# A change to a kernel

A Trainium2 kernel in raw Bass. Each change is traced through the code before it is run; then its result is given, and at the end why.

## The inputs

From the reference program:

~~~python
kernel_name = 'mk_conv_attn_hybrid_d4_conv_nchw256_r4_ad93f4'
~~~

The reference program's inputs, by name, type and shape:

~~~text
x: float32 [8, 64, 16, 16]
L0_conv_w_qkv: float32 [192, 64, 1, 1]
L0_conv_w_dw: float32 [192, 1, 5, 5]
L0_conv_w_pw: float32 [192, 8, 1, 1]
L0_conv_w_proj: float32 [64, 128, 1, 1]
L0_conv_bn_gamma: float32 [64]
L0_conv_bn_beta: float32 [64]
L0_conv_bn_mean: float32 [64]
L0_conv_bn_var: float32 [64]
L1_conv_weight: float32 [64, 64, 3, 3]
L2_attn_Wcq: float32 [64, 24]
L2_attn_q_norm_w: float32 [24]
L2_attn_Wq_nope: float32 [24, 512]
L2_attn_Wq_rope: float32 [24, 256]
L2_attn_Wckv: float32 [64, 32]
L2_attn_kv_norm_w: float32 [32]
L2_attn_Wk_nope: float32 [32, 512]
L2_attn_Wv: float32 [32, 512]
L2_attn_Wk_rope: float32 [64, 16]
L2_attn_W_imp: float32 [64, 1]
L2_attn_Wsel_k: float32 [64, 768]
L2_attn_Wsel_v: float32 [64, 512]
L2_attn_Wwin_k: float32 [64, 768]
L2_attn_Wwin_v: float32 [64, 512]
L2_attn_Wgate: float32 [64, 3]
L2_attn_Wproj: float32 [512, 64]
L2_ffn_router_w: float32 [8, 64]
L2_ffn_w1: float32 [8, 64, 64]
L2_ffn_b1: float32 [8, 64]
L2_ffn_w2: float32 [8, 64, 64]
L2_ffn_b2: float32 [8, 64]
L3_attn_w_qkv: float32 [64, 384]
L3_attn_w_out: float32 [128, 64]
L3_attn_b_out: float32 [64]
L3_ffn_Wr: float32 [64, 8]
L3_ffn_br: float32 [8]
L3_ffn_W1: float32 [8, 64, 128]
L3_ffn_b1: float32 [8, 128]
L3_ffn_W2: float32 [8, 128, 64]
L3_ffn_b2: float32 [8, 64]
L3_ffn_gamma: float32 [64]
L3_ffn_beta: float32 [64]
~~~

## The kernel

This version passes the check below. Parts that the changes do not touch are left out, as marked.

~~~python
from contextlib import ExitStack
import numpy as np
import concourse.bass as bass
from concourse import mybir
ALU = mybir.AluOpType
ACT = mybir.ActivationFunctionType
AX = mybir.AxisListType
F32 = mybir.dt.float32
BF16 = mybir.dt.bfloat16
P = 128
B, C, H, W = 8, 64, 16, 16
T = H * W
NT = T // P
PITCH = 20
HEADS, NOPE, ROPE, VDIM = 16, 32, 16, 32
CQ, CKV = 24, 32
HD = NOPE + ROPE
KEEP, WINDOW = 128, 32
NEG = -1.0e9
E, DE = 8, 64
FF = 128
BR = 3
HB = HEADS * BR
HALF = HEADS // 2
ROW = 64
WIDE = 7 * P
BAND = P + WINDOW
SCALE = 1.0 / float(np.sqrt(np.float32(HD)))
PAIRS5 = [(0, dy, dx) for dy in range(5) for dx in (0, 2)] + [(1, 0, 4), (1, 2, 4), (0, 4, 4)]
PAIRS3 = [(0, dy, 0) for dy in range(3)] + [(1, 0, 2), (0, 2, 2)]
def second_tap(pair, size):
    copy, dy, dx = pair
    dy, dx = (dy, dx + 1) if copy == 0 else (dy + 1, dx)
    return (dy, dx) if dy < size and dx < size else None
PREP = dict(dw_kv=26, dw_q=26, wi_kv=64, wi_q=64, pw_kv=128, pw_q=64, conv1=5 * 64,
            wkn_t=HEADS * CKV)
EARLY = dict(pairmean=128, w_q0=64, w_kv0=128, proj0=128, bn=4, blk8=128, ident=128)
LATE = dict(nw=1, w_v1=512, w_v=512, w_p=4 * 64,
# ... lines 39 to 42 left out
FINAL = dict(f1=E * FF, fb1=E, f2=E * C, fb2=C, gamma=C, beta=C)
MASKS = dict(identb=128, causal_s=128, band_s=128, band_s1=BAND, causal_t=128, band_t=128, band_t0=BAND)
def offsets(table):
    at, out = 0, {}
    for name, n in table.items():
        out[name] = (at, n)
        at += n
    return out, at
def build(nc, x_in, prep_in, early_in, late_in, masks_in, final_in, y_out):
    ctx = ExitStack()
    with ctx:
        def sb(name, shape, dt=F32):
            return ctx.enter_context(nc.sbuf_tensor(name, shape, dt))
        sems = {}
        def S(name):
            if name not in sems:
                sems[name] = ctx.enter_context(nc.semaphore("s_" + name))
            return sems[name]
# ... lines 61 to 65 left out
        late = sb("late", [P, late_n])
        masks = sb("masks", [P, mn], BF16)
        po, pn = offsets(PREP)
        fo, fn = offsets(FINAL)
        pr = sb("pr", [P, 2, 2, 1856])
        kq = sb("kq", [P, HALF, WIDE])
        toks = sb("toks", [P, 7, HEADS, ROW])
        prep = pr[:, 1, :, :].rearrange("p a n -> p (a n)")[:, 0:pn]
        masks32 = kq[:, :, :].rearrange("p k n -> p (k n)")[:, 0:mn]
        final = toks[:, :, :, :].rearrange("p s h d -> p (s h d)")[:, 0:fn]
        def cst(name):
            for table, tile in ((eo, early), (lo, late), (mo, masks), (po, prep), (fo, final)):
                if name in table:
                    a, n = table[name]
                    return tile[:, a:a + n]
        ident, identb = cst("ident"), cst("identb")
        w_p = cst("w_p").rearrange("p (g m) -> p g m", g=4)
        w1 = cst("w1").rearrange("p (g m) -> p g m", g=4)
        w2 = cst("w2").rearrange("p (g m) -> p g m", g=4)
        f1 = cst("f1").rearrange("p (e m) -> p e m", e=E)
        f2 = cst("f2").rearrange("p (e m) -> p e m", e=E)
        ties = cst("ties").rearrange("p (t m) -> p t m", t=NT)
        first8 = cst("first8").rearrange("p (e j) -> p e j", e=E)
        conv1 = cst("conv1").rearrange("p (n m) -> p n m", n=len(PAIRS3))
        dw_kv, dw_q = cst("dw_kv"), cst("dw_q")
        wkn_t = cst("wkn_t").rearrange("p (h m) -> p h m", h=HEADS)
        w_v1, w_v = cst("w_v1"), cst("w_v")
        max_b = masks[:, P:P + 2 * P + BAND]
        score_b = masks32[:, P + 2 * P + BAND:P + 4 * P + 2 * BAND]
        keep = sb("keep", [P, 2 * P + BAND])
        w_sm = sb("w_sm", [P, 84])
        w_cn = sb("w_cn", [P, 2, HALF * HD])
        w_k = sb("w_k", [P, 2, HALF * HD])
        w_kn = sb("w_kn", [P, HEADS * NOPE])
        qtab = kq[:, :, :].rearrange("p k n -> p (k n)")[:, mn:mn + T]
        ropec = sb("ropec", [P, NT, 8])
        ropes = sb("ropes", [P, NT, 2, HALF, 8])
        wc_kv = sb("wc_kv", [P, 13, P])
        wc_q = sb("wc_q", [P, 13, C])
        bin1 = sb("bin1", [P, 5, C])
        binn = sb("binn", [P, 5, C])
        bnc = sb("bnc", [P, 4])
        half = sb("half", [P, 1])
        onesk = sb("onesk", [P, BR, 32])
        meank = sb("meank", [P, P])
# ... lines 111 to 163 left out
        scale_out = nc.dram_tensor("branch_scale", (P, T), F32, kind="Internal").ap()
# ... lines 165 to 192 left out
        YE = 4 * T
# ... lines 194 to 208 left out
        own = prf[:, at + 2 * B * 32 + 32:at + 2 * B * 32 + 36]
# ... lines 210 to 217 left out
        def bank(name, banks=1):
            return ctx.enter_context(nc.psum_tensor(name, [P, 512] if banks == 1 else [P, banks, 512], F32))
        ring, heads = bank("ring", 2), bank("heads", 2)
        PV = bank("pv")
        wide = [ring[:, 0, :], ring[:, 1, :], heads[:, 0, :], heads[:, 1, :]]
        SA, SB_, SC = bank("side_a"), bank("side_b"), bank("side_c")
        def half_window(up, i, dy, dx):
            return img[i][:, dy + up * H // 2:dy + (up + 1) * H // 2, dx:dx + W]
        def window(i, dy, dx):
            return img[i][:, dy:dy + H, dx:dx + W]
        PAIRS = HEADS // 2
        PARTS = 2 * PAIRS
        VALUES = ("v1", "vs", "vw")
        PROJECTED = [(kind, half_) for half_ in range(2) for kind in ("q", "w", "k1", "s")]
        ROTATED = [(kind, half_) for half_ in range(2) for kind in ("q", "w", "s")]
        SLOT = dict(k1=0, w=2, s=4, q=5)
        K1, KW, KS, Q = 0, 2 * P, 4 * P, 5 * P
        ROUNDS = 16
        FINALS = 16 * 11
        VALUE_AT = {2: "v1", 3: "vs", 4: "vw"}
        PROJECT_AT = {8 * half_ + 4 + i: (kind, half_) for half_ in range(2) for i, kind in
                      enumerate(("q", "w", "k1", "s"))}
        TURN_AT = [2 * k + 8 for k in range(PAIRS)]
        MAX_AT = {"A": [2 * k + 9 for k in range(PAIRS)], "B": [2 * k + 10 for k in range(PAIRS)]}
        BACK_AT = [2 * k + 11 for k in range(PAIRS)]
        SUM_AT = [4 * g + 4 for g in range(4)]
        WEIGH_AT = [4 * g + 5 + i for g in range(4) for i in range(BR)]
        FRONT_SLOTS = dict(
            PE=(1, 2, 3, 4, 7, 9, 13, 15, 18, 19, 21, 23, 26, 27, 28, 30),
            DVE=(0, 1, 2, 4, 7, 9, 13, 15, 16, 18, 19, 20, 23, 24, 26, 27, 28, 29, 30),
            ACT=(4, 23, 27, 30),
            POOL=(1, 15, 19, 22),
        )
        BACK_SLOTS = dict(
            PE=(9, 10, 11, 12, 14, 20, 21, 27, 28, 29, 31),
            DVE=(9, 10, 11, 12, 13, 14, 16, 18, 19, 21, 22, 26, 27, 28, 29, 30, 31),
            ACT=(10, 11, 12, 20, 21, 31),
            POOL=(9, 14, 17, 20, 29),
        )
        ORDER = ('filled', 'scored', 'early', 'maxed', 'late', 'turned', 'weighed')
        BEFORE_OUT, BY_DVE = 2, 3
        AHEAD_AT = dict(
            PE=(0, 0, 0, 2, 2, 2, 4, 4, 4, 6, 8, 8, 8, 9, 11, 12, 12, 14, 15, 15, 17, 20, 21, 21, 21, 21, 21, 22, 24, 25, 26, 33, 33, 35, 35, 35, 37, 38, 39, 41),
            ACT=(0, 2, 2, 2, 2, 2, 4, 4, 8, 8, 9, 12, 12, 12, 14, 15, 15, 17, 20, 21, 21, 21, 21, 21, 23, 24, 25, 26, 33, 33, 35, 35, 35, 37, 38, 39, 41),
            DVE=(0, 0, 2, 4, 6, 8, 8, 12, 20, 21, 33, 33),
        )
        FRONT_AT = [ROUNDS * n for n in range(B)]
        HEADS_AT = [ROUNDS * n + ROUNDS for n in range(B)]
        REST_AT = [ROUNDS * n + 3 * ROUNDS for n in range(B)]
        TIMES = range(REST_AT[-1] + ROUNDS)
        def turns(n, t):
            r = t - HEADS_AT[n]
            return [(kind, table.index(r)) for kind, table in (("F", BACK_AT), ("T", TURN_AT)) if r in table]
        def fills(n, t):
            r = t - HEADS_AT[n]
            out = [("V", VALUES.index(VALUE_AT[r - ROUNDS]))] if r - ROUNDS in VALUE_AT else []
            return out + ([("H", PROJECTED.index(PROJECT_AT[r]))] if r in PROJECT_AT else [])
        def maxima_of(n, t):
            r = t - HEADS_AT[n]
            return [(kind, MAX_AT[kind].index(r)) for kind in ("B", "A") if r in MAX_AT[kind]]
        def scores_of(n, t):
            r = t - HEADS_AT[n] - ROUNDS
            return [r] if 0 <= r < ROUNDS else []
        def sums(n, t):
            r = t - HEADS_AT[n] - ROUNDS
            return [SUM_AT.index(r)] if r in SUM_AT else []
        def weighs(n, t):
            r = t - HEADS_AT[n] - ROUNDS
            return [WEIGH_AT.index(r)] if r in WEIGH_AT else []
        def each(units, t):
            return [(n, unit) for n in range(B) for unit in units(n, t)]
        ring_users, heads_users = [], []
# ... lines 290 to 299 left out
        def user_before(users, user):
            i = users.index(user)
            return users[i - 1] if i else (None, None, None)
        block = ctx.enter_context(nc.Block())
        AHEAD = [("T", 0), ("H", 0), ("T", 1), ("H", 1), ("H", 2), ("T", 2), ("H", 3)]
        for u in range(2 * B):
# ... lines 306 to 308 left out
            if u % 2 and u // 2 + 3 < B:
                AHEAD.append(("T", u // 2 + 3))
        def forward(name, ahead, slot):
            for _ in range(AHEAD_AT[name].count(slot)):
                next(ahead)
        def run(name, fronts, backs, restart=None, ahead=None, **hooks):
            for t in TIMES:
                if restart is not None and t % ROUNDS == 0:
                    restart()
                for part in ORDER:
                    if part in hooks:
                        hooks[part](t)
                        continue
                    for n in range(B if part in ("early", "late") else 0):
                        if 2 * (t - FRONT_AT[n]) + (part == "late") in FRONT_SLOTS[name]:
                            next(fronts[n], None)
                        if 2 * (t - REST_AT[n]) + (part == "late") in BACK_SLOTS[name]:
                            next(backs[n], None)
                    if ahead is not None and part in ("early", "late"):
                        forward(name, ahead, 2 * (t - REST_AT[-1]) + (part == "late"))
        def hidden_of(u, j):
            return (heads, ring)[u % 2][:, j % 2, j // 2 * T:(j // 2 + 1) * T]
        def y4_bank(u):
            return (SB_, SC)[u % 2] if u < BEFORE_OUT else PV
        def there(image):
            return 0 <= image < B
        @block.sync
        def _(sp):
# ... lines 337 to 346 left out
            sp.dma_start(w_sm[:, 68:84], late_in[:, a:a + ROPE]).then_inc(S("small_weights"), 16)
            sp.dma_start(masks32, masks_in).then_inc(S("masks"), 16)
            for out, rows, name in ((w_cn, P, "w_q"), (w_k, P, "w_k")):
                a = lo[name][0]
# ... lines 351 to 391 left out
        def _(pool):
            nc.gpsimd.memset(toks[:, :, :, HD:ROW], 0.0).then_inc(S("tok_clear"), 1)
            nc.gpsimd.memset(half[:, :], -0.5).then_inc(S("half"), 1)
            pool.wait_ge(S("half"), 1)
            pool.wait_ge(S("bn_var"), 1)
            nc.gpsimd.tensor_tensor(bnc[:, 1:2], bnc[:, 0:1], half[:, :], ALU.pow).then_inc(S("bn_rstd"), 1)
            pool.wait_ge(S("tok_clear"), 1)
            nc.gpsimd.memset(toks[:, 0:2, :, HD:HD + 1], -1.0).then_inc(S("tok_set"), 1)
            nc.gpsimd.memset(toks[:, 4:5, :, HD + 1:HD + 2], -1.0).then_inc(S("tok_set"), 1)
            nc.gpsimd.memset(toks[:, 2:4, :, HD + 2:HD + 3], -1.0).then_inc(S("tok_set"), 1)
            def rsqrt(n, out, in_, ready, done):
                pool.wait_ge(S(ready), n)
                h = half[:, 0:1]
                if len(in_.shape) == 3:
                    h = h.unsqueeze(2)
                nc.gpsimd.tensor_tensor(out, in_, h.broadcast_to(tuple(in_.shape)), ALU.pow)\
                    .then_inc(S(done), 1)
            def front(n):
                rsqrt(n, gt[:, 1:2], gt[:, 0:1], "gn1_var", "gn1_rstd")
                yield
                rsqrt(n, gt[:, 1:2], gt[:, 0:1], "gn2_var", "gn2_rstd")
                yield
                rsqrt(n, gv[:, :], mv[:, :, 1], "ln1_var", "ln1_rstd")
                yield
                rsqrt(n, rs[:, :, :], ms[:, :, :], "rms_var", "rms_rstd")
                yield
            def back(n, image):
                rsqrt(n, gv2[:, :], mv2[:, :, 1], "ln2_var", "ln2_rstd")
                yield
                for t in range(NT):
                    pool.wait_ge(S("y_biased"), image * NT + t + 1)
                    nc.gpsimd.tensor_tensor(yb[:, t, :, :], yb[:, t, :, :],
                                            comb[:, t, :].unsqueeze(2).broadcast_to((P, E, C)), ALU.mult)\
                        .then_inc(S("y_weighted"), 1)
                yield
                rsqrt(n, gv2[:, :], mv2[:, :, 1], "ln3_var", "ln3_rstd")
                yield
                rsqrt(n, n3[:, 2, :], n3[:, 1, :], "n3_var", "n3_rstd")
                yield
                rsqrt(n, gv2[:, :], mv2[:, :, 1], "ln4_var", "ln4_rstd")
                yield
            def add_branches(of, g):
                pool.wait_ge(S("branch_out"), of * 12 + 3 * g + 3)
                if g == 0 and of > 0:
                    pool.wait_ge(S("attn_out"), of)
                nc.gpsimd.tensor_tensor(oT[:, g, :], ob[:, g % 2, 0, :], ob[:, g % 2, 1, :], ALU.add)\
                    .then_inc(S("pool_add"), 1)
                pool.wait_ge(S("pool_add"), of * 4 + g + 1)
                nc.gpsimd.tensor_tensor(oT[:, g, :], oT[:, g, :], ob[:, g % 2, 2, :], ALU.add)\
                    .then_inc(S("o_summed"), 1)
            def weighed(t):
                for n, u in each(weighs, t):
                    if u % 3 == 2:
                        add_branches(n, u // 3)
            def rope_k1(n):
                pool.wait_ge(S("kr_ready"), n + 1)
                if n:
                    pool.wait_ge(S("turn"), n * PAIRS)
                for d in range(2):
                    a = nc.gpsimd.tensor_tensor(
                        toks[:, 0:2, :, NOPE + 8 * d:NOPE + 8 * d + 8],
                        ka[:, :, d, :].unsqueeze(2).broadcast_to((P, NT, HEADS, 8)),
                        kb[:, :, 1 - d, :].unsqueeze(2).broadcast_to((P, NT, HEADS, 8)), ALU.add)
                a.then_inc(S("k1_roped"), 1)
            def filled(t):
                for n in range(B):
                    if t == HEADS_AT[n] + ROUNDS // 2 - 1:
                        rope_k1(n)
                for n, (kind, k) in each(fills, t):
                    if kind == "V" or PROJECTED[k] not in ROTATED:
                        continue
                    i = ROTATED.index(PROJECTED[k])
                    name, half_ = PROJECTED[k]
                    tokens = 1 if name == "s" else NT
                    at = SLOT[name]
                    pool.wait_ge(S("rope_parts"), n * len(ROTATED) + i + 1)
                    for d in range(2):
                        a = nc.gpsimd.tensor_tensor(
                            toks[:, at:at + tokens, half_ * HALF:half_ * HALF + HALF, NOPE + 8 * d:NOPE + 8 * d + 8],
                            ta[:, i % 2, 0:tokens, d, :, :], tb[:, i % 2, 0:tokens, 1 - d, :, :], ALU.add)
                    a.then_inc(S("roped"), 1)
            run("POOL", [front(n + 1) for n in range(B)], [back(n + 1, n) for n in range(B)],
                weighed=weighed, filled=filled)
            for b in range(B):
                _, mv5, gv5 = stats5[b % 2]
                pool.wait_ge(S("ln5_var"), b + 1)
                nc.gpsimd.tensor_tensor(gv5[:, :], mv5[:, :, 1], half[:, 0:1].broadcast_to((P, NT)), ALU.pow)\
                    .then_inc(S("ln5_rstd"), 1)
        @block.tensor
        def _(pe):
            pe.wait_ge(S("prep"), 16)
            pe.wait_ge(S("early"), 16)
            pe.wait_ge(S("scaled"), 2)
            for i in range(13):
                m = pe.matmul(wide[i // 4][:, (i % 4) * P:(i % 4 + 1) * P],
                              scaled[:, 2 * i:2 * i + 2, :].rearrange("p a c -> p (a c)"), cst("pw_kv"),
                              start=True, stop=True)
            for i in range(13):
# ... lines 490 to 493 left out
            def after(n, *names):
                for name in names:
                    pe.wait_ge(S(name), n)
            def transpose_tok(src, dst, col, done):
                pe.sem_inc(S("pe_gap"), 1)
                for t in range(NT):
                    m = pe.transpose(dst[0:C, col + t * P:col + (t + 1) * P], src[:, t, :], ident)
                m.then_inc(S(done), 1)
            def front(n, mean_bank=SA):
# ... lines 503 to 560 left out
                if n == 1:
                    pe.wait_ge(S("prepared"), 1)
                after(n, "xnT1")
                for t in range(NT):
# ... lines 565 to 671 left out
            def free(users, user):
                kind, n, k = user_before(users, user)
                if kind == "S":
                    pe.wait_ge(S("exp_done"), n * PARTS + k + 1)
                if kind == "T":
                    pe.wait_ge(S("turned"), n * PAIRS + k + 1)
# ... lines 678 to 681 left out
                if kind in ("A", "B"):
                    pe.wait_ge(S("maxima"), n * PARTS + 2 * k + (kind == "B") + 1)
                if kind == "H":
                    pe.wait_ge(S("nope_kept"), n * len(PROJECTED) + k + 1)
                    if PROJECTED[k] in ROTATED:
                        pe.wait_ge(S("rope_parts"), n * len(ROTATED) + ROTATED.index(PROJECTED[k]) + 1)
            def values(unit):
                if unit == "vs":
                    m = pe.matmul(heads[:, 0, :], selH[:, :], w_v[:, :], start=True, stop=True)
                for t in range(NT if unit != "vs" else 0):
                    cols = slice(t * P, (t + 1) * P)
                    if unit == "v1":
                        m = pe.matmul(heads[:, t, :], cnH[:, cols], w_v1[:, :],
                                      start=True, stop=True)
                    else:
                        m = pe.matmul(heads[:, t, :], xnH[:, cols], w_v[:, :], start=True, stop=True)
                m.then_inc(S("values"), 1)
# ... lines 699 to 713 left out
            def turn_pair(k, of):
                if k % 4 == 0:
                    pe.wait_ge(S("nope_kept"), of * len(PROJECTED) + k + 4)
                    pe.wait_ge(S("roped"), of * len(ROTATED) + k // 4 * 3 + 3)
                    pe.wait_ge(S("k1_roped"), of + 1)
                for slot_ in range(7):
                    m = pe.transpose(ring[:, slot_ // 4, slot_ % 4 * P:(slot_ % 4 + 1) * P],
                                     toks[:, slot_, 2 * k:2 * k + 2, :].rearrange("p h d -> p (h d)"), ident)
                m.then_inc(S("turn"), 1)
            def turn_query(k, of):
                pe.wait_ge(S("maxima"), of * PARTS + 2 * k + 2)
                for t in range(NT):
                    m = pe.transpose(ring[:, 0, t * P:(t + 1) * P],
                                     toks[:, SLOT["q"] + t, 2 * k:2 * k + 2, :].rearrange("p h d -> p (h d)"),
                                     ident)
                m.then_inc(S("turn_q"), 1)
# ... lines 730 to 747 left out
            def scores(image, r):
# ... lines 749 to 759 left out
                m.then_inc(S("scores"), 1)
            def prob(g, j, part, a, nn):
                a += part * 1024 + j % 2 * (512, 2 * P + BAND)[part]
                return pr[:, g % 2, j // 2, a:a + nn]
            def denominators(of, g):
                pe.wait_ge(S("masked"), of * PARTS + 4 * (g + 1))
                if g or of:
                    pe.wait_ge(S("branch_out"), of * 12 + 3 * g)
                pieces = [(0, 0, T, 0, 0), (0, P, T, 1, 0), (1, 0, T, 0, T),
                          (2, P, T, 1, P), (2, P, BAND, 1, 3 * P), (2, 0, P, 1, 2 * P)]
                for i, (br, q_, end, part, a) in enumerate(pieces):
                    for j in range(4):
                        m = pe.matmul(PV[32 * j:32 * j + 32, T + q_:T + end], onesk[:, br, :],
                                      prob(g, j, part, a, end - q_), start=(i == 0), stop=(i == 5))
                m.then_inc(S("den_sum"), 1)
            def weigh(of, u):
# ... lines 776 to 784 left out
                for i, (vals, t, q_, end, part, a) in enumerate(pieces):
                    for j in range(4):
                        cols = slice((4 * g + j) * VDIM, (4 * g + j + 1) * VDIM)
                        m = pe.matmul(PV[32 * j:32 * j + 32, q_:end], vals[:, cols] if t is None else vals[:, t, cols],
                                      prob(g, j, part, a, end - q_), start=(i == 0 or q_ == 0),
                                      stop=(i == len(pieces) - 1 or (br, i) == (2, 1)))
                m.then_inc(S("weighed"), 1)
            def scored(t):
                for n, r in each(scores_of, t):
                    free(ring_users, ("S", n, r))
                    scores(n, r)
            def maxed(t):
                for n, (kind, k) in each(maxima_of, t):
                    free(heads_users, (kind, n, k))
                    max_scores(kind, k, n)
            def weighed(t):
                for n, g in each(sums, t):
                    denominators(n, g)
                for n, u in each(weighs, t):
                    weigh(n, u)
            def filled(t):
                for n, (kind, k) in each(fills, t):
                    free(heads_users, (kind, n, k))
                    if kind == "V":
                        values(VALUES[k])
                    else:
                        projected(PROJECTED[k], n)
            def turned(t):
                for n, (kind, k) in each(turns, t):
                    free(ring_users, (kind, n, k))
                    (turn_pair if kind == "T" else turn_query)(k, n)
            def turn_in(image):
                pe.wait_ge(S("x4_fetched"), image + 1)
                if image == 0:
                    pe.wait_ge(S("selT"), B)
                else:
                    pe.wait_ge(S("x4c"), image)
                pe.sem_inc(S("pe_gap"), 1)
                for t in range(NT):
                    m = pe.transpose(SA[:, t * P:(t + 1) * P], x4s[image % 2][:, t, :], ident)
                m.then_inc(S("x4_turned"), 1)
            def hidden(u):
                pe.wait_ge(S("x4c"), u // 2 + 1)
                if u == 0:
                    pe.wait_ge(S("final"), FINALS)
                    pe.wait_ge(S("maxima"), B * PARTS)
                elif u == 1:
                    pe.wait_ge(S("exp_done"), B * PARTS)
                else:
                    pe.wait_ge(S("f_gelu"), u - 1)
# ... lines 835 to 853 left out
            def ahead_of_route():
                for kind, i in AHEAD:
                    {"T": turn_in, "H": hidden, "Y": expert_out}[kind](i)
                    yield
# ... lines 858 to 886 left out
            def turn_out(b):
                pe.wait_ge(S("tf_ready"), b + 1)
                if b >= 1:
                    pe.wait_ge(S("y_copied"), b)
                pe.sem_inc(S("pe_gap"), 1)
                for t in range(NT):
                    m = pe.transpose(SC[0:C, t * P:(t + 1) * P], tf[b % 2][:, t, :], ident)
                m.then_inc(S("f_turned"), 1)
# ... lines 895 to 901 left out
        def _(act):
            def after(n, *names):
                for name in names:
                    act.wait_ge(S(name), n)
            def front(n, image):
                kv_tok = lambda src, at, c: src[:, at:at + T].rearrange("p (t c) -> p t c", t=NT)[:, :, c:c + C]
                after(n, "kv1_turned")
                act.activation(ktok[:, :, C:P], kv_tok(SA, 0, 0), ACT.Relu)
                act.activation(vtok[:, :, C:P], kv_tok(SA, 0, C), ACT.Copy)
                act.activation(ktok[:, :, 0:C], kv_tok(SA, T, 0), ACT.Relu)
                act.activation(vtok[:, :, 0:C], kv_tok(SA, T, C), ACT.Copy).then_inc(S("kv_ready"), 1)
                yield
                if image:
                    act.wait_ge(S("handed"), image * 3)
                after(n, "xn1_turned")
                act.activation(xnT[0:C, :], SA[0:C, 0:T], ACT.Copy).then_inc(S("xnT1"), 1)
                yield
                after(n, "cn_turned")
                act.activation(cnT[0:C, :], SA[0:C, T:2 * T], ACT.Copy, scale=cst("nw")[0:C, :])\
                    .then_inc(S("cnT"), 1)
                after(n, "gate_max")
                act.activation(gs[:, 0:BR], gl[:, :], ACT.Exp, bias=gs[:, 4:5]).then_inc(S("gate_exp"), 1)
                yield
                after(n, "sel_x")
                act.activation(selT[C:P, :], SA[C:P, 0:P], ACT.Copy).then_inc(S("selT"), 1)
                yield
            def back(n, image):
                after(n, "xn2_turned")
                act.activation(xpT[0:C, :], SB_[0:C, 0:T], ACT.Copy).then_inc(S("xnT2"), 1)
                yield
                after(n, "logit_max")
                for t in range(NT):
                    act.activation(pe8[:, t, :], SB_[:, t * E:(t + 1) * E], ACT.Exp, bias=c8[:, t, 1:2],
                                   accum_out=c8[:, t, 2:3]).then_inc(S("logit_exp"), 1)
                yield
                for u in range(2):
                    act.wait_ge(S("hidden"), image * 2 + u + 1)
                    for i in range(2):
                        a = act.activation(hm[:, 2 * u + i, :], (SC, SB_)[u][:, i * T:(i + 1) * T], ACT.Gelu,
                                           bias=cst("b1")[:, 2 * u + i:2 * u + i + 1])
                a.then_inc(S("gelu1"), 1)
                yield
                after(n, "xn3_turned")
                act.activation(xpT[0:C, :], SB_[0:C, 0:T], ACT.Copy).then_inc(S("xnT3"), 1)
                yield
                after(n, "q3_out")
                act.activation(q3[:, :], SC[:, 0:T], ACT.Copy).then_inc(S("q3_copied"), 1)
                yield
                after(n, "token_mean")
                slot = slice(image, image + 1)
                act.activation(xbar[0:C, slot], SC[0:C, 0:1], ACT.Copy).then_inc(S("xbar_kept"), 1)
                act.wait_ge(S("xbar_kept"), n)
                act.sem_inc(S("sc_free"), 1)
                yield
            def scored(t):
                for n, r in each(scores_of, t):
                    k = r // 2
                    g = k // 2
                    if r % 4 == 0 and (g >= 2 or n):
                        act.wait_ge(S("weighed"), n * 12 + 3 * (g - 1))
                    act.wait_ge(S("scores"), n * PARTS + r + 1)
                    if r % 2 == 0:
                        out, in_ = pr[:, g % 2, k % 2, 0:1024].rearrange("p (b n) -> p b n", b=2), ring[:, :, :]
                    else:
                        out = pr[:, g % 2, k % 2, 1024:1856].rearrange("p (b n) -> p b n", b=2)
                        in_ = ring[:, :, 0:2 * P + BAND]
                    act.activation(out, in_, ACT.Exp, scale=SCALE).then_inc(S("exp_done"), 1)
            def filled(t):
                for n, (kind, k) in each(fills, t):
                    if kind == "V":
                        values(n, k)
                    else:
                        projected(n, k)
                handed(t)
            def values(n, i):
                unit = VALUES[i]
                act.wait_ge(S("values"), n * 3 + i + 1)
                if n:
                    act.wait_ge(S("weighed"), n * 12 - 2 + i)
                if unit == "vs":
                    a = act.activation(vs[:, :], heads[:, 0, :], ACT.Copy)
                else:
                    a = act.activation((v1 if unit == "v1" else vw)[:, :, :], heads[:, :, :], ACT.Copy)
                a.then_inc(S("v_kept"), 1)
            def projected(n, i):
                kind, half_ = PROJECTED[i]
                act.wait_ge(S("projected"), n * len(PROJECTED) + i + 1)
                tokens = 1 if kind == "s" else NT
                act.activation(toks[:, SLOT[kind]:SLOT[kind] + tokens, half_ * HALF:(half_ + 1) * HALF, 0:NOPE],
                               heads[:, 0, 0:tokens * T].rearrange("p (t h d) -> p t h d", t=tokens, d=NOPE),
                               ACT.Copy).then_inc(S("nope_kept"), 1)
            def turned(t):
                for n, (kind, k) in each(turns, t):
                    if kind == "T":
# ... lines 996 to 999 left out
                        if n or k >= 2:
                            act.wait_ge(S("max_scores"), n * PARTS + 2 * k - 2)
                        act.activation(kqb[:, k % 2, :], kq[:, k, :], ACT.Copy).then_inc(S("turned_bf16"), 1)
                    else:
# ... lines 1004 to 1006 left out
            def handed(t):
                for n in range(B):
                    for src, dst, rows, name, at in HANDED:
                        if t == HEADS_AT[n] + at + 1:
                            after(n + 1, name)
                            if n:
                                act.wait_ge(S("values"), n * 3 - 3 + at)
                            act.activation(dst[rows, :], src[rows, :], ACT.Copy).then_inc(S("handed"), 1)
            HANDED = ((cnT, cnH, slice(0, C), "cnT", 1), (selT, selH, slice(C, P), "selT", 2),
                      (xnT, xnH, slice(0, C), "xnT1", 3))
            act.sem_inc(S("sc_free"), 1)
            def keep_x4(image):
                act.wait_ge(S("x4_turned"), image + 1)
                if image >= 2:
                    act.wait_ge(S("f_hidden"), 2 * image - 2)
                act.activation(x4c[image % 2][:, :], SA[:, 0:T], ACT.Copy)\
                    .then_inc(S("x4c"), 1)
            def gelu(u):
                act.wait_ge(S("f_hidden"), u + 1)
                if u >= 4:
                    act.wait_ge(S("y4_out"), u - 3)
                for j in range(4):
                    at = u % 2 * 4 + j
                    a = act.activation(hfb[u % 4][:, j, :], hidden_of(u, j), ACT.Gelu, bias=cst("fb1")[:, at:at + 1])
                a.then_inc(S("f_gelu"), 1)
            def keep_y4(u):
                act.wait_ge(S("y4_out"), u + 1)
                for x in range(2):
                    a = act.activation(y4s[u // 2][:, u % 2, x, :], y4_bank(u)[:, x * T:(x + 1) * T], ACT.Identity,
                                       bias=fb4[:, u % 2, x:x + 1])
                a.then_inc(S("y4_kept"), 1)
            def ahead_of_route():
                act.wait_ge(S("final"), FINALS)
                for kind, i in AHEAD:
                    if kind == "Y" and i < BY_DVE:
                        continue
                    {"T": keep_x4, "H": gelu, "Y": keep_y4}[kind](i)
                    yield
# ... lines 1045 to 1062 left out
        def _(dve):
            V = nc.vector
            count = [0]
            def link(ins):
                count[0] += 1
                ins.then_inc(S("dve_chain"), 1)
                dve.wait_ge(S("dve_chain"), count[0])
            def restart():
                count[0] = 0
                dve.sem_clear(S("dve_chain"))
# ... lines 1073 to 1083 left out
            V.tensor_tensor(scaled[:, :, :], cst("wi_kv").unsqueeze(1).broadcast_to((P, 26, C)),
                            dw_kv.unsqueeze(2).broadcast_to((P, 26, C)), ALU.mult).then_inc(S("scaled"), 1)
            V.tensor_tensor(scaled_q[:, :, :], cst("wi_q")[0:C, :].unsqueeze(1).broadcast_to((C, 26, C)),
                            dw_q[0:C, :].unsqueeze(2).broadcast_to((C, 26, C)), ALU.mult)\
# ... lines 1088 to 1097 left out
            def after(n, *names):
                for name in names:
                    dve.wait_ge(S(name), n)
            def tok(src):
                return src[:, 0:NT * C].rearrange("p (t c) -> p t c", t=NT)
            def group_stats(x, which):
                link(V.bn_stats(st[:, 0, :], x[:, :]))
                link(V.bn_aggr(mv[:, 0, :], st[:, 0, :]))
                V.scalar_tensor_tensor(out=mv[:, 0, 1:2], in0=mv[:, 0, 0:1], scalar=mv[:, 0, 0:1],
                                       in1=mv[:, 0, 1:2], op0=ALU.mult, op1=ALU.add)\
                    .then_inc(S(f"gn{which}_stats"), 1)
            def group_var(n, src, which):
                after(n, f"gn{which}_mean")
                link(V.tensor_copy(gm[:, :], src[:, 0:2]))
                link(V.scalar_tensor_tensor(out=gt[:, 0:1], in0=gm[:, 0:1], scalar=gm[:, 0:1],
                                            in1=gm[:, 1:2], op0=ALU.mult, op1=ALU.subtract))
                V.tensor_scalar(gt[:, 0:1], gt[:, 0:1], -1.0, 1e-5, ALU.mult, ALU.add)\
                    .then_inc(S(f"gn{which}_var"), 1)
            def group_apply(n, x, which):
                after(n, f"gn{which}_rstd")
                xv = x[:, :].rearrange("p (h w) -> p h w", h=H)
                for i in range(2):
                    for up in range(2):
                        dy, dx = (2, 2) if not up else (2, 1) if i == 0 else (1, 2)
                        r = slice(C * up, C * up + C)
                        a = V.tensor_scalar(img[i][r, dy:dy + H, dx:dx + W], xv[r], gm[r, 0:1], gt[r, 1:2],
                                            ALU.subtract, ALU.mult)
                if which == 1:
                    a = V.tensor_scalar(xg[:, :], x[:, :], gm[:, 0:1], gt[:, 1:2], ALU.subtract, ALU.mult)
                a.then_inc(S(f"gn{which}_done"), 1)
            def layer_stats(t, st_, mv_, which):
                for i in range(NT):
                    a = V.bn_stats(st_[:, i, :], t[:, i, :])
                link(a)
                for i in range(NT):
                    a = V.bn_aggr(mv_[:, i, :], st_[:, i, :])
                link(a)
                V.tensor_scalar(mv_[:, :, 1], mv_[:, :, 1], 1e-5, None, ALU.add).then_inc(S(f"ln{which}_var"), 1)
            def layer_apply(n, t, mv_, gv_, out, which):
                after(n, f"ln{which}_rstd")
                for i in range(NT):
                    a = V.tensor_scalar(out[:, i, :], t[:, i, :], mv_[:, i, 0:1], gv_[:, i:i + 1],
                                        ALU.subtract, ALU.mult)
                if which < 5:
                    a.then_inc(S(f"xn{which}"), 1)
                else:
                    link(a)
# ... lines 1145 to 1248 left out
            def back(n, image):
# ... lines 1250 to 1308 left out
                V.tensor_scalar(n3[:, 1, :], n3[:, 1, :], 1.0 / 16, 1e-5, ALU.mult, ALU.add)\
                    .then_inc(S("n3_var"), 1)
                link(V.tensor_tensor(t3[:, :, :], t3[:, :, :], cst("bout").unsqueeze(1).broadcast_to((P, NT, C)),
                                     ALU.add))
                yield
# ... lines 1314 to 1337 left out
            for i, src in enumerate(wide):
                k = min(4, 13 - 4 * i)
                V.tensor_copy(wc_kv[:, 4 * i:4 * i + k, :], src[:, 0:k * P].rearrange("p (n m) -> p n m", n=k))
            V.tensor_copy(wc_q[:, 0:8, :], SA[:, :].rearrange("p (n m) -> p n m", n=8))
            link(V.tensor_copy(wc_q[:, 8:13, :], SB_[:, 0:5 * C].rearrange("p (n m) -> p n m", n=5)))
            dve.sem_inc(S("convolution"), 1)
            dve.wait_ge(S("late"), 16)
            dve.wait_ge(S("small_weights"), 32)
            link(V.tensor_scalar(w_sm[:, 68:84], w_sm[:, 68:84], 1.0 / HEADS, None, ALU.mult))
            dve.wait_ge(S("tables"), 1)
            V.tensor_copy(w_kn[32:64, :], heads[32:64, 0, :])
            turned_tab = heads[:, 1, 0:T].rearrange("p (t n) -> p t n", t=NT)
            V.tensor_copy(ropec[:, :, :], turned_tab[:, :, 64:72])
            for x in range(2):
                a = V.tensor_copy(ropes[:, :, x, :, :], turned_tab[:, :, 104 - 8 * x:112 - 8 * x].unsqueeze(2)
                                  .broadcast_to((P, NT, HALF, 8)))
            link(a)
            dve.sem_inc(S("tables_kept"), 1)
            dve.wait_ge(S("masks"), 16)
            link(V.tensor_copy(masks[:, :], masks32))
            link(V.tensor_scalar(keep[:, :], score_b, 0.0, 3.0e38, ALU.is_ge, ALU.mult))
            dve.sem_inc(S("prepared"), 1)
            def filled(t):
                for n, (kind, k) in each(fills, t):
                    if kind == "V" or PROJECTED[k] not in ROTATED:
                        continue
                    i = ROTATED.index(PROJECTED[k])
                    tokens = 1 if PROJECTED[k][0] == "s" else NT
                    dve.wait_ge(S("projected"), n * len(PROJECTED) + k + 1)
                    if i >= 2 or n:
                        dve.wait_ge(S("roped"), n * len(ROTATED) + i - 1)
                    src = heads[:, 1, 0:tokens * P]
                    V.tensor_tensor(ta[:, i % 2, 0:tokens, :, :, :].rearrange("p t x h d -> p t (x h) d"),
                                    src.rearrange("p (t n d) -> p t n d", t=tokens, d=8),
                                    ropec[:, 0:tokens, :].unsqueeze(2).broadcast_to((P, tokens, HEADS, 8)), ALU.mult)
                    V.tensor_tensor(tb[:, i % 2, 0:tokens, :, :, :].rearrange("p t x h d -> p (t x h d)"), src,
                                    ropes[:, 0:tokens, :, :, :].rearrange("p t x h d -> p (t x h d)"), ALU.mult)\
                        .then_inc(S("rope_parts"), 1)
            def scored(t):
                for n, r in each(scores_of, t - 1):
                    k = r // 2
                    part = pr[:, k // 2 % 2, k % 2, 0:1024] if r % 2 == 0 else pr[:, k // 2 % 2, k % 2, 1024:1856]
                    part = part.rearrange("p (j n) -> p j n", j=2)
                    keys = P if r % 2 == 0 else 2 * P + BAND
                    dve.wait_ge(S("exp_done"), n * PARTS + r + 1)
                    V.tensor_tensor(part[:, :, 0:keys], part[:, :, 0:keys],
                                    keep[:, 0:keys].unsqueeze(1).broadcast_to((P, 2, keys)), ALU.min)\
                        .then_inc(S("masked"), 1)
            def maxed(t):
                for n, (kind, k) in each(maxima_of, t):
                    dve.wait_ge(S("max_scores"), n * PARTS + 2 * k + (kind == "B") + 1)
                    q_ = toks[:, SLOT["q"]:SLOT["q"] + 2, 2 * k:2 * k + 2, :]
                    if kind == "A":
                        V.tensor_reduce(q_[:, 1, :, HD], heads[:, :, 0:2 * P], AX.X, ALU.max)
                        V.tensor_reduce(q_[:, :, :, HD + 1].rearrange("p t h -> p h t"),
                                        heads[:, :, 2 * P:4 * P].rearrange("p h (t n) -> p h t n", t=2), AX.X, ALU.max)\
                            .then_inc(S("maxima"), 1)
                    else:
                        V.tensor_reduce(q_[:, 0, :, HD:HD + 3:2],
                                        heads[:, :, 0:2 * P].rearrange("p h (r n) -> p h r n", r=2), AX.X, ALU.max)
                        V.tensor_reduce(q_[:, 1, :, HD + 2], heads[:, :, 2 * P:2 * P + BAND], AX.X, ALU.max)\
                            .then_inc(S("maxima"), 1)
            def invert(of, g):
                dve.wait_ge(S("den_sum"), of * 4 + g + 1)
                if g or of:
                    dve.wait_ge(S("scale_stored"), of * 64 + 16 * g)
                V.reciprocal(rden[:, :], PV[:, T:2 * T]).then_inc(S("inverted"), 1)
            def branch(of, u):
                g, br = u // 3, u % 3
                dve.wait_ge(S("weighed"), of * 12 + u + 1)
                if br == 0:
                    dve.wait_ge(S("scale_loaded"), of * 256 + 64 * g + 64)
                    if g >= 2 or of:
                        dve.wait_ge(S("o_summed"), of * 4 + g - 1)
                V.scalar_tensor_tensor(out=ob[:, g % 2, br, :], in0=PV[:, 0:T], scalar=all_gates[:, of, br:br + 1],
                                       in1=scale[:, br, :], op0=ALU.mult, op1=ALU.mult)\
                    .then_inc(S("branch_out"), 1)
            def weighed(t):
                for n, g in each(sums, t):
                    invert(n, g)
                for n, u in each(weighs, t):
                    branch(n, u)
            def add_beta(images):
                link(V.tensor_tensor(all_t4[:, images, :, :].rearrange("p b t c -> p (b t) c"),
                                     all_t4[:, images, :, :].rearrange("p b t c -> p (b t) c"),
                                     cst("beta").unsqueeze(1).broadcast_to((P, (images.stop - images.start) * NT, C)),
                                     ALU.add))
            def fetch(image):
                if image == 1:
                    dve.wait_ge(S("sel_x"), B)
                if image >= 2:
                    dve.wait_ge(S("x4_turned"), image - 1)
                V.tensor_copy(x4s[image % 2][:, :, :].rearrange("p t (i c) -> p t i c", i=2),
                              all_x4[:, image, :, :].unsqueeze(2).broadcast_to((P, NT, 2, C)))\
                    .then_inc(S("x4_fetched"), 1)
            def keep_y4(u):
                dve.wait_ge(S("y4_out"), u + 1)
                V.tensor_tensor(y4s[u // 2][:, u % 2, :, :], y4_bank(u)[:, :].rearrange("p (x t) -> p x t", x=2),
                                fb4[:, u % 2, :].unsqueeze(2).broadcast_to((P, 2, T)), ALU.add)\
                    .then_inc(S("y4_kept"), 1)
            def ahead_of_route():
                for kind, i in AHEAD:
                    if kind == "T":
                        fetch(i)
                        yield
                    if kind == "Y" and i < BY_DVE:
                        if i == 0:
                            dve.wait_ge(S("final"), FINALS)
                        keep_y4(i)
                        yield
                add_beta(slice(0, B - 1))
                yield
            ahead = ahead_of_route()
            run("DVE", [first_front] + [front(n + 1, n) for n in range(1, B)], [back(n + 1, n) for n in range(B)],
                restart, ahead=ahead, scored=scored, maxed=maxed, weighed=weighed, filled=filled)
            restart()
            forward("DVE", ahead, 32)
            blocks = ident.rearrange("p (e c) -> p e c", e=4)
            V.tensor_reduce(eye, blocks.rearrange("p e c -> p c e"), AX.X, ALU.add)
            V.memset(wdiag[:, :, :], 0.0)
            link(V.tensor_reduce(own, blocks, AX.X, ALU.add))
            add_beta(slice(B - 1, B))
            R = slice(0, B)
            dve.wait_ge(S("route_logits"), 1)
            link(V.tensor_tensor(lr[R, :], SC[R, 0:E], cst("br3")[R, :], ALU.add))
            link(V.tensor_reduce(rt[R, 0:1], lr[R, :], AX.X, ALU.max))
            V.tensor_scalar(rt[R, 1:2], rt[R, 0:1], -1.0, None, ALU.mult).then_inc(S("route_max"), 1)
            forward("DVE", ahead, 33)
            dve.wait_ge(S("route_exp"), 1)
            link(V.reciprocal(rt[R, 3:4], rt[R, 2:3]))
# ... lines 1468 to 1476 left out
            V.tensor_scalar(rt[R, 5:6], rt[R, 4:5], -1.0, None, ALU.mult).then_inc(S("route_max"), 1)
            forward("DVE", ahead, 34)
            dve.wait_ge(S("route_exp"), 2)
            link(V.reciprocal(rt[R, 7:8], rt[R, 6:7]))
            link(V.tensor_scalar(lr[R, :], lr[R, :], rt[R, 7:8], None, ALU.mult))
            p_e = lr[R, :].unsqueeze(2).broadcast_to((B, E, E))
            p_j = lr[R, :].unsqueeze(1).broadcast_to((B, E, E))
            V.tensor_tensor(r8[R], p_j, p_e, ALU.is_gt)
            link(V.tensor_tensor(r8b[R], p_j, p_e, ALU.is_equal))
# ... lines 1486 to 1495 left out
            link(V.tensor_scalar(rw[R, :], rw[R, :], rt[R, 11:12], float(T), ALU.mult, ALU.mult))
            V.tensor_tensor(wdiag[R], rw[R, :].unsqueeze(1).broadcast_to((B, B, E)),
                            ident[R, 0:B].unsqueeze(2).broadcast_to((B, B, E)), ALU.mult).then_inc(S("route2"), 1)
            forward("DVE", ahead, 35)
            dve.wait_ge(S("route_bc"), 1)
            link(V.tensor_tensor(wpick, SC[:, P:P + B * E].rearrange("p (n e) -> p n e", e=4),
                                 own.unsqueeze(1).broadcast_to((P, 2 * B, 4)), ALU.mult))
            link(V.tensor_reduce(wpart, wpick, AX.X, ALU.add))
            for images in (slice(0, 2), slice(2, B)):
                n = slice(2 * images.start, 2 * images.stop)
                V.tensor_tensor(wsel[:, n, :], eye.unsqueeze(1).broadcast_to((P, n.stop - n.start, 32)),
                                wpart[:, n].unsqueeze(2).broadcast_to((P, n.stop - n.start, 32)), ALU.mult)\
                    .then_inc(S("wsel"), 1)
# ... lines 1509 to 1575 left out
def _pack(table, parts):
    out = np.zeros((P, sum(table.values())), np.float32)
    at = 0
    for name, n in table.items():
        a = np.asarray(parts[name])
        out[:a.shape[0], at:at + n] = a.reshape(a.shape[0], n)
        at += n
    return out
def _swap(a):
    n = a.shape[-1] // 2
    return np.concatenate([a[..., n:], a[..., :n]], -1)
# ... lines 1587 to 1666 left out
def kernel(**inputs):
    import concourse.bacc as _bacc
    from concourse.bass_utils import run_bass_kernel_spmd as _run
    arrays = _lay_out({k: np.asarray(v) for k, v in inputs.items()})
    arrays = {k: np.ascontiguousarray(v) for k, v in arrays.items()}
    nc = _bacc.Bacc("TRN2", target_bir_lowering=False, num_devices=1)
    args = [nc.dram_tensor("in_" + k, v.shape, mybir.dt.from_np(v.dtype), kind="ExternalInput").ap()
            for k, v in arrays.items()]
    args.append(nc.dram_tensor("y", (B, C, T), F32, kind="ExternalOutput").ap())
    build(nc, *args)
    r = _run(nc, [{"in_" + k: v for k, v in arrays.items()}], core_ids=[0])
    return r.results[0]["y"].reshape(B, C, H, W)
~~~

## The check

Each version is built for the chip and then run in the instruction-level simulator with its race detector on. The run must end, and the outputs must be finite and agree with the reference within bounds. A version can fail by a data race, a semaphore race, a deadlock, NaN or inf, wrong values, a read of memory that it has not written, or a refusal by the build. The simulator fills memory that was never written with NaN and refuses most reads of bytes that still belong to an earlier tile.

## Change 1, to the kernel above

~~~diff
--- before.py
+++ after.py
@@ -443,6 +443,27 @@
                 for n, u in each(weighs, t):
                     if u % 3 == 2:
                         add_branches(n, u // 3)
+            def scored(t):
+                for n, r in each(scores_of, t - 1):
+                    k = r // 2
+                    part = pr[:, k // 2 % 2, k % 2, 0:1024] if r % 2 == 0 else pr[:, k // 2 % 2, k % 2, 1024:1856]
+                    part = part.rearrange("p (j n) -> p j n", j=2)
+                    keys = P if r % 2 == 0 else 2 * P + BAND
+                    if n == 0 and r == 0:
+                        pool.wait_ge(S("prepared"), 1)
+                    pool.wait_ge(S("exp_done"), n * PARTS + r + 1)
+                    a = nc.gpsimd.affine_select(part[:, :, 0:P], part[:, :, 0:P], [[0, 2], [1, P]], ALU.is_ge, 0.0, base=0,
+                                                channel_multiplier=-1)
+                    if r % 2:
+                        band = part[:, :, P:2 * P + BAND]
+                        nc.gpsimd.affine_select(part[:, :, P:2 * P], part[:, :, P:2 * P], [[0, 2], [1, P]], ALU.is_ge, 0.0,
+                                                base=0, channel_multiplier=-1)
+                        nc.gpsimd.affine_select(part[:, :, 2 * P:keys], part[:, :, 2 * P:keys], [[0, 2], [1, BAND]],
+                                                ALU.is_ge, 0.0, base=0, channel_multiplier=-1)
+                        a = nc.gpsimd.affine_select(band, band, [[0, 2], [1, P + BAND]], ALU.is_ge, 0.0, base=WINDOW - 1,
+                                                    channel_multiplier=1)
+                    a\
+                        .then_inc(S("masked"), 1)
             def rope_k1(n):
                 pool.wait_ge(S("kr_ready"), n + 1)
                 if n:
@@ -471,7 +492,7 @@
                             ta[:, i % 2, 0:tokens, d, :, :], tb[:, i % 2, 0:tokens, 1 - d, :, :], ALU.add)
                     a.then_inc(S("roped"), 1)
             run("POOL", [front(n + 1) for n in range(B)], [back(n + 1, n) for n in range(B)],
-                weighed=weighed, filled=filled)
+                scored=scored, weighed=weighed, filled=filled)
             for b in range(B):
                 _, mv5, gv5 = stats5[b % 2]
                 pool.wait_ge(S("ln5_var"), b + 1)
@@ -1373,16 +1394,6 @@
                     V.tensor_tensor(tb[:, i % 2, 0:tokens, :, :, :].rearrange("p t x h d -> p (t x h d)"), src,
                                     ropes[:, 0:tokens, :, :, :].rearrange("p t x h d -> p (t x h d)"), ALU.mult)\
                         .then_inc(S("rope_parts"), 1)
-            def scored(t):
-                for n, r in each(scores_of, t - 1):
-                    k = r // 2
-                    part = pr[:, k // 2 % 2, k % 2, 0:1024] if r % 2 == 0 else pr[:, k // 2 % 2, k % 2, 1024:1856]
-                    part = part.rearrange("p (j n) -> p j n", j=2)
-                    keys = P if r % 2 == 0 else 2 * P + BAND
-                    dve.wait_ge(S("exp_done"), n * PARTS + r + 1)
-                    V.tensor_tensor(part[:, :, 0:keys], part[:, :, 0:keys],
-                                    keep[:, 0:keys].unsqueeze(1).broadcast_to((P, 2, keys)), ALU.min)\
-                        .then_inc(S("masked"), 1)
             def maxed(t):
                 for n, (kind, k) in each(maxima_of, t):
                     dve.wait_ge(S("max_scores"), n * PARTS + 2 * k + (kind == "B") + 1)
@@ -1449,7 +1460,7 @@
                 yield
             ahead = ahead_of_route()
             run("DVE", [first_front] + [front(n + 1, n) for n in range(1, B)], [back(n + 1, n) for n in range(B)],
-                restart, ahead=ahead, scored=scored, maxed=maxed, weighed=weighed, filled=filled)
+                restart, ahead=ahead, maxed=maxed, weighed=weighed, filled=filled)
             restart()
             forward("DVE", ahead, 32)
             blocks = ident.rearrange("p (e c) -> p e c", e=4)
~~~

### Trace

1. Hunks in order.
 - Hunk 1 adds `scored(t)` to the Pool block. It takes `part` of `pr`, waits on `prepared` once and on `exp_done` each time. It issues one `affine_select` for even r and four for odd r, and the last increments `masked`.
 - Hunk 2 adds `scored=scored` to Pool's `run`.
 - Hunk 3 removes DVE's `scored`: its `exp_done` wait, the `min` with `keep`, and the `masked` increment.
 - Hunk 4 drops `scored=scored` from DVE's `run`.
 No PSUM bank, allocation or semaphore name is new.

2. Shapes.
 - For even r, `part` is 1024 columns viewed as [128, 2, 512], and 0:128 is selected with pattern [[0,2],[1,128]], so counts match.
 - For odd r, 1024:1856 is 832 columns, viewed as [128, 2, 416], and keys = 2*128+160 = 416.
 - The slices are 0:128, 128:256, 256:416 (160 = BAND) and band = 128:416 (288 = P+BAND). All patterns match and nothing leaves the tile.
 - The operands are fp32 in SBUF. Pool may not touch PSUM, and `pr` comes from `sb`, so the memory is legal for the engine.

3. Does the `masked` count survive? PE's `denominators` waits for `of * PARTS + 4 * (g + 1)`. Pool gives one increment per (n, r): 16 per image, 128 in all. For n=0, g=0 the wait is 4, met by r=0..3. For n=7, g=3 it is 112+16 = 128. The DVE increment is gone, so one engine raises it. The count matches.

4. Could Pool's in-order stream close a cycle?
 - At relative slot 4, PE needs masked ≥ 4. Pool handles r=3 there, because it uses `scores_of` at t-1.
 - `scored` stands before `weighed` in `ORDER`, so Pool reaches this mask before `add_branches` of the same slot. With u=2 at relative slot 7, `add_branches(0, 0)` waits `branch_out` ≥ 3. The masks for g=0 were issued three slots earlier.
 - ACT's exp at r=8, n=0 waits weighed ≥ 3, which rests on masks r=0..3 only.
 - The last mask, r=15 of image 7, falls at relative slot 16 after scoring began. That is HEADS_AT[7]+32 = 160, inside TIMES, which ends at 7*16+48+16 = 176.
 The printed waits show no cycle. `scores`, `weigh` and parts of `front` and `back` are partly left out.

5. Waits that left DVE: only `exp_done`. `keep` is still written by DVE and now has no printed reader. The `prepared` wait on Pool is redundant for data, since the selects read no mask table. Buffer reuse of `pr` stays with ACT: for r % 4 == 0 and g >= 2 or n > 0 it waits `weighed`, which PE reaches only after `masked`. The next exp write is therefore ordered after Pool's masking of the older contents. That chain holds.

6. Is the causal part equal to the old one? The old `keep` came from `score_b`, columns 544:960 of the mask table: `causal_t` at 544, `band_t` at 672, `band_t0` at 800. By `denominators`, part columns are queries and partitions are keys. Predicate 0 + q - p >= 0 retains q >= p. For p=0, q=0 is kept; for p=64, q=63 gives -1 and is zeroed; for p=127 only q=127 remains of 128. In `band_t0`, q runs 0..159, and p=127 keeps 127..159. This fits the names of the tables, whose bytes `_shape_constants` leaves out.

7. Is the window part equal? The last odd-r select has pattern [[0,2],[1,P+BAND]], base 31 and channel multiplier +1.
 - The value is 31 + p + j, with p 0..127 and j 0..287. The minimum is 31 and the maximum 445, so the condition is always true and nothing is zeroed.
 - A window of 32 needs 31 + p - q >= 0. For key p=0, query q=100, that is -69 and should vanish, while the new expression is 131 and keeps it.
 - A joined range would also need q restarted at j=128, since `band_t0` begins there.
 - Branch 2 reads these columns: pieces (2,P,T,1,P), (2,P,BAND,1,3P) and (2,0,P,1,2P). Query 127 thus sums 128 keys, and query 128 sums all of key tile 0 plus its own key, instead of 32 keys. Both numerator and denominator change.
 The window branch becomes a finite but different attention. That is a value fault in every image; `_shape_constants` is unseen, but WINDOW, BAND and the `band_*` names leave little room.

8. Neighbours on Pool: do the four selects of an odd r depend on one another?
 - A: 0:128. B: in place on 128:256. C: in place on 256:416. D: in place on 128:416.
 - D reads and rewrites exactly what B and C wrote. Between C and D no line increments or waits; only D carries `masked`.
 - For n=0, r=1 the tile is pr[:, 0, 0, 1024:1856], and D's first half-row is columns 1152:1440. B covers 1152:1280 and C 1280:1440.

9. Does the engine itself order B and C before D? The Trainium skill's GPSIMD Engine Reference says completion gates what waits on the instruction's semaphore and does not hold back the next Pool instruction. A core starts N+1 when it finishes its share of N. The stale case it measures is partitions written by a different core; here partitions line up core by core, so silicon may well give the right bytes. It gives no completion fence between consecutive instructions.

10. How does this kernel treat the same dependence on the same engine? `add_branches` writes `oT[:, g, :]`, increments `pool_add`, then has `pool.wait_ge(S("pool_add"), of * 4 + g + 1)` before the second in-place add. Those operands also line up partition by partition. Pool likewise waits `tok_clear` before its memsets over cleared columns, and `half` before reading it. On DVE every dependent pair goes through `link`. Where two Pool instructions share one increment, as in `rope_k1` with d=0 and d=1, their outputs are disjoint columns. The new C→D and B→D pairs are thus the only printed dependent Pool pairs with no semaphore between them. By the detector's terms these are two accesses to the same SBUF bytes with nothing ordering them.

11. Is A also at risk through the shared increment? PE reads 0:128 after D's `masked`. This has the form of `rope_k1`, where the last of two Pool instructions announces both. No overlap among Pool writes is involved, so it is a lesser matter than D.

12. Weighing. Two faults stand. The unordered in-place overlap appears at the first odd part, image 0, r=1, on every schedule, since no wait exists to cover it; the detector would meet it during the run. The always-true window predicate would show only when outputs are compared. The race is therefore expected first. If the detector accepts queue order for aligned Pool accesses, wrong values are the expected result.

Verdict before the run: it fails with a data race (chance of passing: 3 in 100).

### Result

The version failed with a data race.

~~~text
RaceCondition: Single-core race (core 0)
READ(pr) without proper synchronization with prior op WRITE(pr) which is Pool instruction #37, but this READ is only synchronized with Pool instructions through #33.
Prior Instruction I-403 :  PL TensorScalarAffineSelect out=[dt.float32@pr_set+1152:[[7424, 128], [416, 2], [1, 128]]] in=[R[Pool_zero], dt.float32@pr_set+1152:[[7424, 128], [416, 2], [1, 128]]] base=0 pattern=[[0, 2], [1, 128]] channel_multiplier=-1 compare_op=AluOpType.is_ge fill_value=nan 
Current Instruction I-405 :  PL TensorScalarAffineSelect out=[dt.float32@pr_set+1152:[[7424, 128], [416, 2], [1, 288]]] in=[R[Pool_zero], dt.float32@pr_set+1152:[[7424, 128], [416, 2], [1, 288]]] base=31 pattern=[[0, 2], [1, 288]] channel_multiplier=1 compare_op=AluOpType.is_ge fill_value=nan  update:S[s_masked]++1
~~~

## Trying a fix

Steps 8 to 10 found it: I-403 (base=0, Pool #37) is B, and I-405 (base=31) is D, which reads from 1152 synchronized only through #33. A completion wait before D is needed. Step 7's always-true window predicate, hidden behind this race, also needs mending.

~~~diff
--- before.py
+++ after.py
@@ -456,11 +456,14 @@
                                                 channel_multiplier=-1)
                     if r % 2:
-                        band = part[:, :, P:2 * P + BAND]
                         nc.gpsimd.affine_select(part[:, :, P:2 * P], part[:, :, P:2 * P], [[0, 2], [1, P]], ALU.is_ge, 0.0,
                                                 base=0, channel_multiplier=-1)
                         nc.gpsimd.affine_select(part[:, :, 2 * P:keys], part[:, :, 2 * P:keys], [[0, 2], [1, BAND]],
-                                                ALU.is_ge, 0.0, base=0, channel_multiplier=-1)
-                        a = nc.gpsimd.affine_select(band, band, [[0, 2], [1, P + BAND]], ALU.is_ge, 0.0, base=WINDOW - 1,
-                                                    channel_multiplier=1)
+                                                ALU.is_ge, 0.0, base=0, channel_multiplier=-1)\
+                            .then_inc(S("causal_cut"), 1)
+                        pool.wait_ge(S("causal_cut"), (n * PARTS + r + 1) // 2)
+                        nc.gpsimd.affine_select(part[:, :, P:2 * P], part[:, :, P:2 * P], [[0, 2], [-1, P]], ALU.is_ge, 0.0,
+                                                base=WINDOW - 1, channel_multiplier=1)
+                        a = nc.gpsimd.affine_select(part[:, :, 2 * P:keys], part[:, :, 2 * P:keys], [[0, 2], [-1, BAND]],
+                                                    ALU.is_ge, 0.0, base=WINDOW - 1, channel_multiplier=1)
                     a\
                         .then_inc(S("masked"), 1)
~~~

The wait on `causal_cut` orders both window selects after the causal ones; its count runs from 1 to 64, one per odd part. Splitting at column 256 restarts the query, and step -1 gives 31 + p - q >= 0. The two window selects touch disjoint columns. One more semaphore is allocated. The remaining risks are the unprinted table edge, which might include a distance of 32, and an ordering in left-out lines that rested on the removed DVE wait. A pass is likely. Chance of passing: 80 in 100.

The patched version passed the check.

The run confirms that the patched version is race-free under the check and within its bounds; it was not run on a chip. It cures the fault with a real completion wait. The increment stands on C alone; the check takes it to cover B, the earlier Pool instruction, as well. No run tested the wait or the new window predicate alone. The forecast's distance-of-32 risk was a guess at the unprinted tables.

## Why change 1 failed

The rule comes from the message: a Pool read must be synchronized with the earlier Pool write of the same bytes, and queue order alone does not count. Before the change each part was masked by one DVE `min` with `keep`, so no second mask reread the bytes.

On a chip the harm is unclear. All operands start at partition 0, so each core rereads its own partitions. The Trainium skill's GPSIMD Engine Reference reports stale reads for partitions that a different core wrote (not run).

The trace in hindsight. The forecast of a data race was right. Steps 8 to 10 decided it. The message names B to D; C to D is real in the code but unnamed. One sentence of the trace is false as written, though the forecast does not rest on it.

It is in step 10: "On DVE every dependent pair goes through `link`". DVE's `filled` rewrites `ta[:, i % 2, ...]` two units later without `link`. It waits for `roped`, which Pool raises after `rope_parts`. That pair is ordered by semaphores instead. Step 4 leans on left-out lines and step 7 on left-out tables, as they say.

The result settles step 12's doubt about whether queue order suffices for the checker. No run compared outputs under the always-true window test of step 7 (31 to 445), so its effect is not run. The patched version replaces it: its window selects use steps of -1 on each block, giving 31 + p - q.

To carry over. When a Pool instruction rereads bytes that an earlier Pool instruction wrote, as when one mask is split into several in-place selects, check that a completion increment covers the first and that a wait, direct or through another engine, stands before the second, or that an explicit drain stands between them, since an increment on the last alone orders nothing among them. Evaluate each select's predicate at its corners as well.
